# A change to a kernel

A Trainium2 kernel in raw Bass. Each change is traced through the code before it is run; then its result is given, and at the end why.

## The inputs

The reference program's inputs, by name, type and shape:

~~~text
x: float32 [64, 128, 256]
ctx_1024: float32 [64, 128, 256]
mask_BxS2_ik0: int32 [64, 128]
g_xattn: float32 [1]
g_ffn: float32 [1]
L0_xattn_Wq: float32 [256, 256]
L0_xattn_bq: float32 [256]
L0_xattn_Wk: float32 [256, 256]
L0_xattn_bk: float32 [256]
L0_xattn_Wv: float32 [256, 256]
L0_xattn_bv: float32 [256]
L0_ffn_Wg: float32 [8, 256]
L0_ffn_W1: float32 [8, 512, 256]
L0_ffn_W2: float32 [8, 256, 512]
L0_ffn_W3: float32 [8, 512, 256]
~~~

## The kernel

This version passes the check below. Parts that the changes do not touch are left out, as marked.

~~~python
from contextlib import ExitStack
import numpy as np
import concourse.bass as bass
from concourse import mybir
F32 = mybir.dt.float32
BF16 = mybir.dt.bfloat16
FP16 = mybir.dt.float16
F32R = mybir.dt.float32r
I32 = mybir.dt.int32
U32 = mybir.dt.uint32
ALU = mybir.AluOpType
ACT = mybir.ActivationFunctionType
AX_X = mybir.AxisListType.X
P = 128
D = 256
HEADS = 16
DH = 16
GB = 4
GT = GB * P
KD = D // P
VW = 32
EPS = 1e-5
# ... lines 23 to 26 left out
ROW = D + E
RG = 32
TILES = HEADS * RG // P
MASK_ROW, MAX_ROW = 1, RG - 1
A_K, B_K = RG - 1, RG
MAGIC = 1597463007.0
Q_SENT, K_SENT = 16 * 4, 16 * 5
LN_OPS = 16
ROUNDS = 10
DVE_CUTS, ACT_CUTS = 3, 3
# ... lines 37 to 42 stand in the diff
OT_AT = 2
R_AT, ST_AT = P, 2 * P
class Batch:
    def __init__(self, k, s, total):
# ... lines 47 to 52 left out
    def times(self, n, more=0):
        return self.k * (8 * n) + (self.s * n + more)
# ... lines 55 to 57 left out
    def tok(self):
# ... lines 59 to 65 left out
class Group:
    def __init__(self, k, p, total):
        self.k, self.p, self.total = k + p // 2, p % 2, total
    def on(self, n):
        return Group(self.k, self.p + n, self.total)
    @property
    def ok(self):
        return 0 <= 2 * self.k + self.p < self.total
    def times(self, n, more=0):
        return self.k * (2 * n) + (self.p * n + more)
    def turn(self, n, more=0):
        return self.k * n + more
    @property
    def tok(self):
        return self.k * (2 * GT) + self.p * GT
    @property
    def tile(self):
        return self.k * (2 * P) + self.p * P
def wait(eng, sem, value):
    if value > 0:
        eng.wait_ge(sem, value)
class Chain:
    def __init__(self, eng, sem, base=0):
        self.eng, self.sem, self.base, self.n = eng, sem, base, 0
    def link(self, ins):
        ins.then_inc(self.sem, 1)
        self.n += 1
        self.eng.wait_ge(self.sem, self.base + self.n)
def attention(nc, ctx, w, x, ctx_t, mask, g_x, wq, bq, wk, bk, wv, bv, wg_t, out, rows, scores_t,
              mask_bias):
    n_tok = x.shape[0]
    NB = n_tok // P
    NG = NB // GB
    def sb(name, shape, dt=F32):
        return ctx.enter_context(nc.sbuf_tensor(name, shape, dt))
    def sem(name):
        return ctx.enter_context(nc.semaphore(name))
    def bank(name, dt=F32):
        return ctx.enter_context(nc.psum_tensor(name, [P, 512], dt))
    ident = w["ident"]
    w_raw = [sb(f"w_raw_{i}", [P, KD, D]) for i in "kqv"]
    w_hi = [sb(f"w_hi_{i}", [P, KD, D], F32R) for i in "kqv"]
    w_lo = [sb(f"w_lo_{i}", [P, KD, D], F32R) for i in "kqv"]
    wg_sb = sb("wg_sb", [P, KD, GB, E])
    bq_sb, bk_sb = sb("bq_sb", [P, KD]), sb("bk_sb", [P, KD])
    bv_sb = sb("bv_sb", [P, D])
    gx_raw, gx = sb("gx_raw", [P, 1]), sb("gx", [P, 1])
    mask_nat = sb("mask_nat", [NB, P], I32)
    bias_nat = sb("bias_nat", [NB, P])
    x_in = [sb(f"x_in{p}", [P, GB, D]) for p in range(2)]
    c_t = sb("c_t", [P, KD, GT])
# ... lines 117 to 122 stand in the diff
    q_val, k_val = sb("q_val", [P, KD, GT]), sb("k_val", [P, KD, GT])
    q_st = [sb(f"q_st{p}", [P, TILES, GT]) for p in range(2)]
    k_st = [sb(f"k_st{p}", [P, TILES, GT]) for p in range(2)]
    v_aug = [sb(f"v_aug{p}", [P, GB, HEADS, VW]) for p in range(2)]
# ... lines 127 to 130 left out
    o_n_last = sb("o_n_last", [P, D])
    rden, rden_g, o_n = sb("rden", [P, HEADS]), sb("rden_g", [P, HEADS]), sb("o_n", [P, D])
    x_res = [sb(f"x_res{p}", [P, GB, D]) for p in range(2)]
    x2 = [sb(f"x2_{p}", [P, GB, D]) for p in range(2)]
    stats2 = sb("stats2", [P, 6])
    mv2 = [sb(f"mv2_{p}", [P, GB, 2]) for p in range(2)]
    v2, y2, t2 = sb("v2", [P, GB]), sb("y2", [P, GB]), sb("t2", [P, GB])
    nm2 = sb("nm2", [P, GB])
    v3, y3, t3, nm3 = sb("v3", [P, GB]), sb("y3", [P, GB]), sb("t3", [P, GB]), sb("nm3", [P, GB])
# ... lines 140 to 149 left out
    a_ps = [bank(f"a_ps{i}") for i in range(2)]
    b_ps = [bank(f"b_ps{i}") for i in range(2)]
    pv_ps = bank("pv_ps")
    f_ps = bank("f_ps")
    m_ps = bank("m_ps")
    o_ps = bank("o_ps")
    s_wq, s_wk, s_wv, s_misc = sem("s_wq"), sem("s_wk"), sem("s_wv"), sem("s_misc")
    s_ones, s_zero, s_rows1 = sem("s_ones"), sem("s_zero"), sem("s_rows1")
    s_bias, s_bias_st, s_gx = sem("s_bias"), sem("s_bias_st"), sem("s_gx")
# ... lines 159 to 162 left out
    s_mv1, s_ln1, s_xn = sem("s_mv1"), sem("s_ln1"), sem("s_xn")
    s_st1 = sem("s_st1")
    f_done = sem("f_done")
    f_free = [sem(f"f_free{i}") for i in range(2)]
    q_done, k_done = sem("q_done"), sem("k_done")
    s_q = [sem(f"s_q{p}") for p in range(2)]
    s_k = [sem(f"s_k{p}") for p in range(2)]
# ... lines 170 to 172 left out
    b_done, exp_done, pv_done, pv_out = sem("b_done"), sem("exp_done"), sem("pv_done"), sem("pv_out")
# ... lines 174 to 178 left out
    s_out = [sem(f"s_out{p}") for p in range(2)]
    s_row, s_scr, rm_done = w["s_row"], w["s_scr"], w["rm_done"]
    s_const, s_turn, s_same_ps, s_same = sem("s_const"), sem("s_turn"), sem("s_same_ps"), sem("s_same")
# ... lines 182 to 187 stand in the diff
    def steps(eng, step):
        for g in range(NG):
            for j in range(GB):
# ... lines 191 to 193 left out
    def group(n):
        return Group(n // 2, n % 2, NG)
    def first(g):
        return 2 * g.k + g.p == 0
    def at_last(b, g, j):
# ... lines 199 to 206 stand in the diff
            def load_const(dst, src, ready):
                sp.dma_start(dst, src).then_inc(ready, 16)
            def square(m):
                return m.rearrange("(k p) n -> p k n", p=P)
            def over_rows(v):
                return v.rearrange("(a n) -> a n", a=1).to_broadcast([P, v.shape[0]])
            def load_x(g):
                if g.ok:
                    wait(sp, s_xn, g.times(4, -4))
                    sp.dma_start(x_in[g.p][:], x[bass.ds(g.tok, GT), :].rearrange("(t p) d -> p t d", p=P)).then_inc(s_x[g.p], 16)
            def load_c(g):
                if g.ok:
                    wait(sp, cl_done, g.times(KD))
                    sp.dma_start(c_t[:], ctx_t[:, bass.ds(g.tok, GT)].rearrange("(k p) t -> p k t", p=P)).then_inc(s_c, 16)
            def load_mask(g):
                if g.ok:
                    wait(sp, f_free[1], g.times(4, -6))
                    sp.dma_start(mask_b[g.p][:], mask.rearrange("b (a s) -> a (b s)", a=1)[:, bass.ds(g.tok, GT)].to_broadcast([P, GT])).then_inc(s_mask[g.p], 16)
            def spread(st, val, m, s):
                return st[0:P:2, 2 * m + s, :], val[s:P:2, m, :]
            def stack_q(g):
                if not g.ok:
                    return
                wait(sp, b_done, g.times(16, -16))
                for m in range(KD):
                    sp.wait_ge(q_done, g.times(2, m + 1))
# ... lines 233 to 249 stand in the diff
                    sp.dma_start(x_res[g.p][:], x[bass.ds(g.tok, GT), :].rearrange("(t p) d -> p t d", p=P)).then_inc(s_res[g.p], 16)
            def max_rows(b):
                if b.ok:
                    sp.wait_ge(neg_done, b.times(1, 1))
                    sp.dma_start(q_st[b.group.p][MAX_ROW:P:RG, :, b.j * P:(b.j + 1) * P], neg_m[b.s % 2][:]).then_inc(s_m[b.s % 2], 16)
            def store_x2(g):
                if g.ok:
                    sp.wait_ge(x2_done, g.times(4, 4))
                    sp.dma_start(out[bass.ds(g.tok, GT), :].rearrange("(t p) d -> p t d", p=P), x2[g.p][:]).then_inc(s_out[g.p], 16)
            def store_rows(g):
                if g.ok:
                    sp.wait_ge(st_out, g.times(1, 1))
# ... lines 262 to 289 stand in the diff
                if b.j == 0:
                    if first(g):
                        load_c(g.on(2))
                        load_x(g.on(2))
                        load_mask(g.on(2))
# ... lines 295 to 298 left out
                if b.j == 2:
                    stack_q(g.on(1))
                    store_rows(g.on(-3))
                    load_x(g.on(3))
                if b.j == 3:
                    load_c(g.on(3))
                    load_mask(g.on(3))
# ... lines 306 to 310 left out
            for p in range(2):
                sp.wait_ge(s_out[p], 16 * (NG // 2))
            sp.wait_ge(s_rows1, 16 * 2)
# ... lines 314 to 326 stand in the diff
                for _ in range(3):
                    c.link(pool.tensor_tensor(t[:], y[:], y[:], ALU.mult))
                    c.link(pool.tensor_tensor(t[:], t[:], v[:], ALU.mult))
                    c.link(pool.tensor_scalar(t[:], t[:], -0.5, 1.5, ALU.mult, ALU.add))
                    c.link(pool.tensor_tensor(y[:], y[:], t[:], ALU.mult))
            def scales(c, mv, v, y, t, nm):
                rsqrt(c, mv[:, :, 1], v, y, t)
                c.link(pool.tensor_tensor(t[:], mv[:, :, 0], y[:], ALU.mult))
                c.link(pool.tensor_scalar(nm[:], t[:], -1.0, None, ALU.mult))
                assert c.n == LN_OPS
            def ln1(g):
# ... lines 338 to 344 stand in the diff
                    wait(pool, xn2_done, g.times(4))
                    scales(Chain(pool, ln2, g.times(LN_OPS)), mv2[g.p], v2, y2, t2, nm2)
            def context_lo(g):
                if g.ok:
                    wait(pool, f_done, g.times(8, -8))
# ... lines 350 to 352 left out
            def add_rows(b):
                if b.ok:
# ... lines 355 to 360 left out
                    pool.tensor_tensor(x2[g.p][:, b.j, :], o_n[:], x_res[g.p][:, b.j, :], ALU.add).then_inc(x2_done, 1)
            def search_consts():
                c = Chain(pool, s_turn)
# ... lines 364 to 367 left out
                                          pattern=[[E, GB]], channel_multiplier=-1))
                for i in range(CUTS):
                    pool.memset(nth[:, i:i + 1], i + 1.0).then_inc(s_const, 1)
# ... lines 371 to 378 stand in the diff
                add_rows(b.back(4))
                if b.j == 1:
                    ln1(g.on(2))
# ... lines 382 to 385 left out
                if at_last(b, 0, 0):
# ... lines 387 to 389 left out
            ln2_scales(group(NG - 2))
            add_rows(batch(NB - 3))
            add_rows(batch(NB - 2))
# ... lines 393 to 399 stand in the diff
                    act.activation(xn_hi[:, k, :], f_bank(g, k)[:], ACT.Copy).then_inc(xh_done, 1)
            def weights_hi(i, ready):
                act.wait_ge(ready, 32)
                act.activation(w_hi[i][:], w_raw[i][:], ACT.Copy).then_inc(wh_done, 1)
            def context_hi(g):
                if g.ok:
                    act.wait_ge(s_c, g.times(16, 16))
                    wait(act, f_done, g.times(8, -8))
                    for k in range(KD):
                        act.activation(c_hi[g.p][:, k, :], c_t[:, k, :], ACT.Copy).then_inc(ch_done, 1)
            def q_out(g, m):
                if g.ok:
                    f_wait(g, 4 + m)
# ... lines 413 to 424 stand in the diff
                        act.activation(xn[:, t, :], x_in[g.p][:, t, :], ACT.Identity, bias=nm1[:, t:t + 1],
                                       scale=y1[:, t:t + 1]).then_inc(s_xn, 1)
            def exp(b, q, ps=b_ps):
                if b.ok:
                    act.wait_ge(b_done, b.times(4, q + 1))
# ... lines 430 to 432 left out
                    act.activation(p_t[b.s % 2][:, 4 * r:4 * r + 4, :], ps[q % 2][:].rearrange("p (h s) -> p h s", s=P),
                                   ACT.Exp, scale=SCALE).then_inc(exp_done, 1)
            def negate(b):
                if b.ok:
                    act.wait_ge(mt_done, b.times(1, 1))
                    wait(act, s_m[b.s % 2], b.turn(2, 16))
                    act.activation(neg_m[b.s % 2][:], m_ps[0:HEADS, 0:P], ACT.Copy, scale=-1.0).then_inc(neg_done, 1)
            def pv_copy(b, ps=pv_ps):
                if b.ok:
                    act.wait_ge(pv_done, b.times(1, 1))
                    wait(act, ot_done, b.times(1, -1))
                    act.activation(o_t[b.s % 2][:], ps[:].rearrange("p (a s) -> p a s", s=P), ACT.Copy).then_inc(pv_out, 1)
            def normalise2(g, ts):
                if g.ok:
                    act.wait_ge(ln2, g.times(LN_OPS, LN_OPS))
                    wait(act, s_row[g.p], g.turn(16))
                    for t in ts:
                        act.activation(row[g.p][:, t, 0:D], x2[g.p][:, t, :], ACT.Identity, bias=nm2[:, t:t + 1],
                                       scale=y2[:, t:t + 1]).then_inc(xn2_done, 1)
            def xt2_copy(g, k, ps=pv_ps):
                if g.ok:
                    act.wait_ge(xt2_done, g.times(2, k + 1))
                    wait(act, r_done, g.times(1))
                    act.activation(xn2_t[:, k, :], ps[:], ACT.Copy).then_inc(xt2_out, 1)
            def router_out(g):
# ... lines 458 to 477 stand in the diff
                    xt2_copy(g.on(-3), b.j)
                exp(b.back(2), 0)
                negate(b.back(1))
                exp(b.back(2), 1)
                if b.j == 0:
                    if first(g):
# ... lines 484 to 497 left out
                    q_out(f, 0)
                    normalise2(g.on(-2), (0, 1))
                if b.j == 2:
# ... lines 501 to 506 stand in the diff
                for t in ts:
                    act.activation(row[1][:, t, 0:D], x2[1][:, t, :], ACT.Identity, bias=nm3[:, t:t + 1],
                                   scale=y3[:, t:t + 1]).then_inc(n_act, 1)
            def last_turned():
                act.wait_ge(xt_last, 1)
                act.wait_ge(r_done, NG - 1)
                act.activation(xn2_t[:, 0, :], pv_ps[:], ACT.Copy).then_inc(xo_act, 1)
# ... lines 514 to 516 left out
            xt2_copy(group(NG - 3), 1, f_ps)
# ... lines 518 to 521 left out
            for q in range(4):
                exp(batch(NB - 1), q, b_ps if q < 2 else a_ps)
            pv_copy(batch(NB - 2))
            pv_copy(batch(NB - 1), f_ps)
            normalise2(group(NG - 2), range(GB))
            xt2_copy(group(NG - 2), 0, b_ps[1])
            xt2_copy(group(NG - 2), 1, a_ps[1])
            last_rows((0, 2))
            router_out(group(NG - 2))
            last_turned()
            router_out(group(NG - 1))
            act.wait_ge(s_const, CUTS)
# ... lines 534 to 546 stand in the diff
                for t in ts:
                    dve.bn_aggr(mv1[:, t, :], stats1[:, t, :]).then_inc(s_mv1, 1)
            def weights_rest(i):
                dve.wait_ge(wh_done, i + 1)
                dve.tensor_tensor(w_lo[i][:], w_raw[i][:], w_hi[i][:].bitcast(F32), ALU.subtract).then_inc(wl_done, 1)
            def xn_rest(g, k):
                if g.ok:
                    dve.wait_ge(xh_done, g.times(2, k + 1))
# ... lines 555 to 577 stand in the diff
                if b.ok:
                    dve.wait_ge(a_done, b.times(4, q + 1))
                    if q == 0:
                        wait(dve, mt_done, b.times(1, -1))
                    dve.tensor_reduce(m_sb[b.s % 2][:, 4 * q:4 * q + 4], a_ps[q % 2][:].rearrange("p (h s) -> p h s", s=P),
                                      AX_X, ALU.max).then_inc(max_done, 1)
            def row_scores(g):
                if g.ok:
                    dve.wait_ge(st_done, g.times(1, 1))
                    dve.tensor_copy(row[g.p][:, :, D:ROW],
                                    m_ps[:, ST_AT:ST_AT + P].rearrange("p (t e) -> p t e", e=VW)[:, :, 0:E]).then_inc(st_out, 1)
# ... lines 589 to 594 left out
            def again():
                dve.wait_ge(w["s_id"], 2)
                dve.tensor_copy(expert_of[:].rearrange("p (n e) -> p n e", e=E),
                                ident[0:E, 0:E].unsqueeze(1).to_broadcast([E, CHUNKS, E])).then_inc(s_again, 1)
                dve.tensor_copy(row_of[:].rearrange("p (n e) -> p n e", e=VW),
                                ident[0:VW, 0:VW].unsqueeze(1).to_broadcast([VW, GB, VW])).then_inc(s_again, 1)
            def of_turns():
                dve.wait_ge(s_same_ps, 1)
                dve.tensor_copy(turn[:], m_ps[:, R_AT + P:R_AT + P + GB]).then_inc(s_same, 1)
                dve.tensor_copy(same[:], m_ps[:, R_AT:R_AT + P]).then_inc(s_same, 1)
                dve.tensor_scalar(same_act[:], m_ps[:, R_AT:R_AT + P], -0.5, 0.0, ALU.mult, ALU.add).then_inc(s_same, 1)
                dve.tensor_scalar(off_expert[:], m_ps[:, R_AT:R_AT + P], 1.0, BIG, ALU.subtract, ALU.mult).then_inc(s_same, 1)
            folds = [0]
            def fold(v0, v1, u):
# ... lines 609 to 611 left out
                if u == 0:
                    dve.tensor_scalar(to, by_turn[:, v0:v1, 0, :], turn[:, 0:1], 0.0, ALU.mult, ALU.add).then_inc(s_fold, 1)
                else:
                    dve.scalar_tensor_tensor(out=to, in0=by_turn[:, v0:v1, u, :], scalar=turn[:, u:u + 1], in1=to,
                                             op0=ALU.mult, op1=ALU.add).then_inc(s_fold, 1)
# ... lines 617 to 626 left out
            def first_cuts():
                c = Chain(dve, s_bound, 2)
                dve.tensor_scalar(low[0][:], own_ends[:, 1:2], -1.0, None, ALU.mult).then_inc(s_low, 1)
# ... lines 630 to 634 left out
                dve.tensor_scalar(cuts[:, 0:CUTS], nth[:], steps_[:, 0:1], low[0][:, 0:1], ALU.mult, ALU.add).then_inc(s_cut, 1)
                dve.tensor_copy(cuts[:, SLOTS - 1:SLOTS], low[0][:]).then_inc(s_top, 1)
            def divide(b, ps=o_ps):
# ... lines 638 to 642 left out
                dve.reciprocal(rden[:], o[:, :, DH]).then_inc(rd_done, 1)
            def scale_out(b, ps=o_ps, to=o_n):
# ... lines 645 to 647 left out
                dve.tensor_scalar(rden_g[:], rden[:], gx[:, 0:1], None, ALU.mult).then_inc(rg_done, 1)
# ... lines 649 to 651 left out
                o = ps[:].rearrange("p (h v) -> p h v", v=VW)
                dve.tensor_tensor(to[:].rearrange("p (h d) -> p h d", d=DH), o[:, :, 0:DH],
                                  rden_g[:].unsqueeze(2).to_broadcast([P, HEADS, DH]), ALU.mult).then_inc(ot_out, 1)
            def row_stats(b):
                if not b.ok:
                    return
                g = b.group
                dve.wait_ge(x2_done, b.times(1, 1))
                wait(dve, mv2_done, b.times(1))
                dve.bn_stats(stats2[:], x2[g.p][:, b.j, :]).then_inc(st2_done, 1)
# ... lines 662 to 688 stand in the diff
                    if first(b.group):
                        xn_rest(f, 0)
                    xn_rest(f, 1)
# ... lines 692 to 714 left out
                if at_last(b, 0, 1):
                    of_turns()
                for u in range(GB):
                    if at_last(b, NG - 1, u):
# ... lines 719 to 721 left out
            def add_last():
                b = batch(NB - 1)
                dve.wait_ge(ot_out, NB)
                dve.wait_ge(s_res[1], b.group.turn(16, 16))
# ... lines 726 to 741 stand in the diff
                    dve.tensor_scalar(row[1][:, t, 0:D], x2[1][:, t, :], y3[:, t:t + 1], nm3[:, t:t + 1], ALU.mult,
                                      ALU.add).then_inc(n_dve, 1)
            def last_turned():
                dve.wait_ge(xt_last, 2)
                dve.wait_ge(r_done, NG - 1)
                dve.tensor_copy(xn2_t[:, 1, :], o_ps[:]).then_inc(xo_dve, 1)
# ... lines 748 to 765 left out
            divide(batch(NB - 1), b_ps[0])
            scale_out(batch(NB - 1), b_ps[0], o_n_last)
# ... lines 768 to 773 left out
            last_turned()
            fold_last(2)
            first_cuts()
# ... lines 777 to 790 stand in the diff
                else:
                    pe.wait_ge(f_free[1 - i], g.times(4, (u - 1) // 2 + 1))
                if u < 2:
                    pe.wait_ge(s_xn, g.times(4, 4))
                    for t in range(GB):
                        mm = pe.transpose(ps[:, t * P:(t + 1) * P], xn[:, t, u * P:(u + 1) * P], ident[:])
                elif u < 6:
                    w_, hi, lo = (0, c_hi[g.p], c_lo[g.p]) if u < 4 else (1, xn_hi, xn_lo)
                    if first(g):
                        pe.wait_ge(wl_done, w_ + 1)
# ... lines 801 to 808 stand in the diff
                        mm = pe.matmul(ps[:], a[w_][:, k, cols], x_[:, k, :], start=(n == 0), stop=(n == len(passes_) - 1))
                else:
                    if first(g):
                        pe.wait_ge(wl_done, 3)
                    for t in range(2):
                        tok = slice((2 * (u - 6) + t) * P, (2 * (u - 6) + t + 1) * P)
                        passes_ = [(x_[g.p], a, k) for x_, a in ((c_hi, w_hi), (c_hi, w_lo), (c_lo, w_hi)) for k in range(KD)]
                        for n, (x_, a, k) in enumerate(passes_):
                            mm = pe.matmul(ps[:, t * D:(t + 1) * D], x_[:, k, tok], a[2][:, k, :], start=(n == 0), stop=(n == len(passes_) - 1))
                mm.then_inc(f_done, 1)
            def scores(b, x):
                back = b.back(2)
                if b.ok:
                    g = b.group
                    if x == 0 and b.j == 0:
                        pe.wait_ge(s_q[g.p], g.turn(Q_SENT, Q_SENT))
                        pe.wait_ge(s_k[g.p], g.turn(K_SENT, K_SENT))
# ... lines 826 to 830 left out
                for t in range(TILES):
                    for i in range(2):
                        if b.ok:
                            r, tok = RG * (2 * x + i), slice(b.j * P, (b.j + 1) * P)
# ... lines 835 to 839 left out
                    for i in range(2):
                        if back.ok:
                            r, tok = RG * (2 * (1 - x) + i), slice(back.j * P, (back.j + 1) * P)
# ... lines 843 to 845 left out
                            if t == TILES - 1:
                                mm.then_inc(b_done, 1)
            def values(b, q, back, ps=pv_ps):
                if not b.ok:
                    return
                if q == 0:
                    if b.j in (1, 2) and back.ok:
                        pe.wait_ge(xt2_out, back.times(2, b.j))
                    pe.wait_ge(f_free[1], b.group.times(4, 4))
                    pe.wait_ge(f_free[0], b.group.times(4, 4))
# ... lines 856 to 880 left out
            def scores_back(g, b):
                if g.ok:
                    pe.wait_ge(r_out, g.times(1, 1))
                    m_free(b)
                    pe.transpose(m_ps[:, ST_AT:ST_AT + P], scores_of(g), ident[:]).then_inc(st_done, 1)
            def turns(b):
                pe.wait_ge(s_turn, 3)
                pe.wait_ge(s_again, 2)
                pe.wait_ge(f_free[1], 4)
                m_free(b)
                pe.matmul(m_ps[:, R_AT:R_AT + P], expert_of[:], expert_of[:], start=True, stop=True)
                pe.matmul(m_ps[:, R_AT + P:R_AT + P + GB], row_of[:], in_turn[:], start=True, stop=True).then_inc(s_same_ps, 1)
# ... lines 893 to 897 left out
            def max_t(b):
                use, g = b.back(1), b.group.on(-3)
                if use.ok:
                    if use.k + use.s == 0:
                        pe.wait_ge(f_free[1], 4)
# ... lines 903 to 908 left out
                    pe.transpose(m_ps[0:HEADS, 0:P], m_sb[use.s % 2][:], ident[:]).then_inc(mt_done, 1)
# ... lines 910 to 927 left out
            def last_scores(b, x):
# ... lines 929 to 932 left out
                ps, p, tok = (b_ps, a_ps)[x], b.group.p, slice(b.j * P, (b.j + 1) * P)
                for t in range(TILES):
                    for i in range(2):
# ... lines 936 to 938 left out
                        if t == TILES - 1:
                            mm.then_inc(b_done, 1)
            def last_back():
                pe.wait_ge(pv_out, NB - 1)
                pe.wait_ge(ot_out, NB - 1)
                for t in range(GB):
                    pe.wait_ge((n_act, n_dve)[t % 2], t // 2 + 1)
                    for k, ps in enumerate((pv_ps, o_ps)):
                        mm = pe.transpose(ps[:, t * P:(t + 1) * P], row[1][:, t, k * P:(k + 1) * P], ident[:])
                        if t == GB - 1:
                            mm.then_inc(xt_last, 1)
            def last_router():
                pe.wait_ge(r_out, NG - 1)
                for k in range(KD):
                    pe.wait_ge((xo_act, xo_dve)[k], 1)
                    for t in range(GB):
# ... lines 955 to 967 stand in the diff
                    front(g.on(1), 0)
                front(g.on(1), 2 * b.j + 1)
                for q in range(4):
# ... lines 971 to 987 left out
            pe.wait_ge(f_free[0], 4 * NG)
            pe.wait_ge(f_free[1], 4 * NG)
# ... lines 990 to 1017 left out
def choose_and_run(nc, ctx, w, rows, scores_t, g_f, w1_t, w3_t, w2_t, out):
# ... lines 1019 to 1024 left out
    NG = n_tok // GT
# ... lines 1026 to 1031 left out
    def sb(name, shape, dt=F32):
        return ctx.enter_context(nc.sbuf_tensor(name, shape, dt))
    def sem(name):
        return ctx.enter_context(nc.semaphore(name))
# ... lines 1036 to 1056 left out
    before, tile_diff, from_last = sb("before", [TP, TP], FP16), sb("tile_diff", [TP, TP], FP16), sb("from_last", [TP, TP], FP16)
# ... lines 1058 to 1102 left out
    s_xg = [[sem(f"s_xg{p}_{h}") for h in range(HT)] for p in range(2)]
# ... lines 1104 to 1110 left out
    def sync(sp):
# ... lines 1112 to 1119 left out
        sp.dma_start(gf_raw[:], g_f.rearrange("(a n) -> a n", a=1).to_broadcast([P, 1])).then_inc(s_g, 16)
# ... lines 1121 to 1135 left out
    def gpsimd(pool):
# ... lines 1137 to 1150 left out
        c.link(pool.affine_select(out=less_half[:, 0:T], in_=less_half[:, 0:T], compare_op=ALU.is_ge, fill=0.0,
                                  base=T - 1, pattern=[[0, T]], channel_multiplier=-1))
        c.link(pool.affine_select(out=less_half[:, T:TP], in_=less_half[:, T:TP], compare_op=ALU.is_ge, fill=0.0,
                                  base=-T, pattern=[[0, T]], channel_multiplier=1))
        c.link(pool.affine_select(out=less_before[:], in_=less_half[:], compare_op=ALU.is_ge, fill=0.0, base=-1,
                                  pattern=[[1, TP]], channel_multiplier=-1))
        c.link(pool.tensor_scalar(before[:], less_before[:], -1.0, 0.0, ALU.mult, ALU.add))
        c.link(pool.memset(from_last[:], 0.0))
        c.link(pool.affine_select(out=from_last[:], in_=from_last[:], compare_op=ALU.not_equal, fill=1.0, base=1,
                                  pattern=[[-1, TP]], channel_multiplier=1))
        c.link(pool.memset(from_last[:, T:T + 1], 0.0))
        c.link(pool.memset(tile_diff[:], 0.0))
        c.link(pool.affine_select(out=tile_diff[:], in_=tile_diff[:], compare_op=ALU.not_equal, fill=1.0, base=0,
                                  pattern=[[-1, TP]], channel_multiplier=1))
# ... lines 1165 to 1173 left out
        def gather(e, halves):
# ... lines 1175 to 1181 left out
            for h in halves:
                pool.wait_ge(s_idx, HT * e + h + 1)
                for st in range(h * TT, (h + 1) * TT):
                    pool.indirect_dma_start(xg[e % 2][:, st, :], None, rows[:, :],
                                            bass.IndirectOffsetOnAxis(ap=idx[e % 2][:, st:st + 1], axis=0)).then_inc(s_xg[e % 2][h], 16)
        def add(e):
# ... lines 1188 to 1190 left out
            for st in range(ST):
                pool.wait_ge(y_out, ST * e + st + 1)
                pool.indirect_dma_start(out[:, :], bass.IndirectOffsetOnAxis(ap=idx_add[e % 2][:, st:st + 1], axis=0),
                                        y[st][:], None, compute_op=ALU.add).then_inc(s_add[st], 16)
# ... lines 1195 to 1201 left out
    def scalar(act):
# ... lines 1203 to 1211 left out
        def weights_hi(e, i):
            if e < E:
                act.wait_ge(s_w[e % 2], 48 * (e // 2) + 48)
                if i < 2:
                    wait(act, h3_done, HID * (e - 1))
                else:
                    wait(act, y_done, ST * (e - 1))
                act.activation(w_hi[e % 2][i][:], raw_w[e % 2][i][:], ACT.Copy).then_inc(w_hi_done, 1)
# ... lines 1220 to 1225 left out
        def weigh(e):
            if e < E:
                act.wait_ge(s_raw, e + 1)
                wait(act, s_wt, e)
                act.activation(e_s[:], raw_s[:], ACT.Exp, bias=neg_top[:, e:e + 1], accum_out=sum_s[:]).then_inc(s_es, 1)
# ... lines 1231 to 1239 left out
        def y_copy(e, st):
# ... lines 1241 to 1243 left out
            act.activation(y[st][:], y_ps[st % 2][:, 0:D], ACT.Copy, scale=weight[e % 2][:, st:st + 1]).then_inc(y_out, 1)
# ... lines 1245 to 1249 left out
        act.activation(gf[:], gf_raw[:], ACT.Tanh).then_inc(s_gf, 1)
# ... lines 1251 to 1271 left out
    def vector(dve):
# ... lines 1273 to 1278 left out
        def top(r):
# ... lines 1280 to 1286 left out
            if r == 2:
                dve.wait_ge(s_top, 3)
                dve.tensor_scalar(neg_top[:], top_all[:], -1.0, None, ALU.mult).then_inc(s_top, 1)
# ... lines 1290 to 1294 left out
        def next_base(r):
            if r == ROUNDS - 1:
                return
            if r > 0:
                dve.scalar_tensor_tensor(out=low[r % 2][:], in0=passes[:, r - 1:r], scalar=steps[:, r - 1:r], in1=low[1 - r % 2][:],
                                         op0=ALU.mult, op1=ALU.add).then_inc(s_low, 1)
                dve.wait_ge(s_low, r + 1)
            dve.tensor_scalar(base[:], nth[:], steps[:, r + 1:r + 2], low[r % 2][:, 0:1], ALU.mult, ALU.add).then_inc(s_base, 1)
        def decide(r):
# ... lines 1304 to 1307 left out
            if r < ROUNDS - 1:
                dve.wait_ge(s_base, r + 1)
                dve.scalar_tensor_tensor(out=cuts[:, CUTS * (r + 1):CUTS * (r + 2)], in0=steps[:, r:r + 1].to_broadcast([P, CUTS]),
                                         scalar=passes[:, r:r + 1], in1=base[:], op0=ALU.mult, op1=ALU.add).then_inc(s_cut, 1)
# ... lines 1312 to 1613 left out
    with nc.Block() as block:
        @block.sync
        def _(sp):
            sync(sp)
        @block.gpsimd
        def _(pool):
            gpsimd(pool)
        @block.scalar
        def _(act):
            scalar(act)
        @block.vector
        def _(dve):
            vector(dve)
        @block.tensor
        def _(pe):
            tensor(pe)
def build(nc, x, ctx_t, mask, g_x, g_f, wq, bq, wk, bk, wv, bv, wg_t, w1_t, w3_t, w2_t, out):
# ... lines 1631 to 1633 left out
    mask_bias = nc.dram_tensor("mask_scratch", (1, n_tok), F32, kind="Internal").ap()
    with ExitStack() as whole:
        w = {"ident": whole.enter_context(nc.sbuf_tensor("ident", [P, P], F32)),
             "sc": whole.enter_context(nc.sbuf_tensor("sc", [P, n_tok // CHUNKS], F32)),
             "rm": whole.enter_context(nc.sbuf_tensor("rm", [P, 2, n_tok // GT], F32)),
             "nth": whole.enter_context(nc.sbuf_tensor("nth", [P, CUTS], F32)),
             "powers": whole.enter_context(nc.sbuf_tensor("powers", [P, ROUNDS], F32)),
             "steps": whole.enter_context(nc.sbuf_tensor("steps", [P, ROUNDS], F32)),
             "cuts": whole.enter_context(nc.sbuf_tensor("cuts", [P, SLOTS], F32)),
             "low": [whole.enter_context(nc.sbuf_tensor(f"low{i}", [P, 1], F32)) for i in range(2)],
             "ends": whole.enter_context(nc.sbuf_tensor("ends", [P, 2], F32)),
             "same": whole.enter_context(nc.sbuf_tensor("same", [P, P], FP16)),
             "same_act": whole.enter_context(nc.sbuf_tensor("same_act", [P, P], FP16)),
             "xg": [whole.enter_context(nc.sbuf_tensor(f"xg{p}", [P, n_tok // E // P, ROW], F32)) for p in range(2)],
             "s_id": whole.enter_context(nc.semaphore("s_id")),
             "s_ends": whole.enter_context(nc.semaphore("s_ends")),
             "s_cut": whole.enter_context(nc.semaphore("s_cut")),
             "s_low": whole.enter_context(nc.semaphore("s_low")),
             "s_top": whole.enter_context(nc.semaphore("s_top")),
             "s_sign": whole.enter_context(nc.semaphore("s_sign")),
             "s_scr": whole.enter_context(nc.semaphore("s_scr")),
             "s_row": [whole.enter_context(nc.semaphore(f"s_row{p}")) for p in range(2)],
             "rm_done": whole.enter_context(nc.semaphore("rm_done")),
# ... lines 1657 to 1700 left out
~~~

## The check

Each version is built for the chip and then run in the instruction-level simulator with its race detector on. The run must end, and the outputs must be finite and agree with the reference within bounds. A version can fail by a data race, a semaphore race, a deadlock, NaN or inf, wrong values, a read of memory that it has not written, or a refusal by the build. The simulator fills memory that was never written with NaN and refuses most reads of bytes that still belong to an earlier tile.

## Change 1, to the kernel above

~~~diff
--- before.py
+++ after.py
@@ -37,6 +37,7 @@
 CUTS = DVE_CUTS + ACT_CUTS
 SLOTS = CUTS * ROUNDS + 2
 SEEN = 14
+WARM = 20
 LAST_OPS = 12
 CHUNKS = P // E
 BIG = 1e30
@@ -117,6 +118,7 @@
     c_hi = [sb(f"c_hi{p}", [P, KD, GT], F32R) for p in range(2)]
     c_lo = [sb(f"c_lo{p}", [P, KD, GT], F32R) for p in range(2)]
     mask_b = [sb(f"mask_b{p}", [P, GT], I32) for p in range(2)]
+    warm = sb("warm", [P, 512], BF16)
     stats1, mv1 = sb("stats1", [P, GB, 6]), sb("mv1", [P, GB, 2])
     v1, y1, t1, nm1 = sb("v1", [P, GB]), sb("y1", [P, GB]), sb("t1", [P, GB]), sb("nm1", [P, GB])
     xn, xn_hi, xn_lo = sb("xn", [P, GB, D]), sb("xn_hi", [P, KD, GT], F32R), sb("xn_lo", [P, KD, GT], F32R)
@@ -182,6 +184,7 @@
     s_fold, s_ends, s_bcast, s_bound, s_low = sem("s_fold"), w["s_ends"], sem("s_bcast"), sem("s_bound"), w["s_low"]
     s_cut, s_top = w["s_cut"], w["s_top"]
     s_again, rg_done = sem("s_again"), sem("rg_done")
+    s_warm, s_ln0, s_vones = sem("s_warm"), sem("s_ln0"), sem("s_vones")
     ln2_last, n_act, n_dve = sem("ln2_last"), sem("n_act"), sem("n_dve")
     xt_last, xo_act, xo_dve = sem("xt_last"), sem("xo_act"), sem("xo_dve")
     expert_of, row_of = sb("expert_of", [E, P]), sb("row_of", [VW, P])
@@ -199,8 +202,12 @@
         return 2 * b.group.k + b.group.p == g and b.j == j
     def scores_of(g):
         return scores_all[:, bass.ds(g.tile, P)]
-    def f_bank(g, i):
-        return m_ps if i == 1 and first(g) else f_ps
+    def f_bank(g, u):
+        if first(g):
+            return (f_ps, m_ps, a_ps[0], a_ps[1], b_ps[0], b_ps[1], pv_ps, o_ps)[u]
+        return f_ps
+    def f_place(g, u):
+        return (2, 3, 0, 1, 4, 5, 6, 7)[u] if first(g) else u
     with nc.Block() as block:
         @block.sync
         def _(sp):
@@ -233,17 +240,20 @@
                     for s in range(2):
                         to, from_ = spread(q_st[g.p], q_val, m, s)
                         sp.dma_start(to, from_).then_inc(s_q[g.p], 16)
+            def mask_row(g):
+                wait(sp, b_done, g.times(16, -16))
+                sp.dma_start(k_st[g.p][MASK_ROW:P:RG, :, :],
+                             mask_bias[0:1, bass.ds(g.tok, GT)].unsqueeze(1).to_broadcast([P // RG, TILES, GT])).then_inc(s_k[g.p], 16)
             def stack_k(g):
                 if not g.ok:
                     return
-                wait(sp, b_done, g.times(16, -16))
+                if not first(g):
+                    mask_row(g)
                 for m in range(KD):
                     sp.wait_ge(k_done, g.times(2, m + 1))
                     for s in range(2):
                         to, from_ = spread(k_st[g.p], k_val, m, s)
                         sp.dma_start(to, from_).then_inc(s_k[g.p], 16)
-                sp.dma_start(k_st[g.p][MASK_ROW:P:RG, :, :],
-                             mask_bias[0:1, bass.ds(g.tok, GT)].unsqueeze(1).to_broadcast([P // RG, TILES, GT])).then_inc(s_k[g.p], 16)
             def residual(g):
                 if g.ok:
                     wait(sp, x2_done, g.times(4, -4))
@@ -262,28 +272,23 @@
                     sp.dma_start(rows[bass.ds(g.tok, GT), :].rearrange("(t p) d -> p t d", p=P), row[g.p]).then_inc(s_row[g.p], 16)
             load_x(Group(0, 0, NG))
             load_c(Group(0, 0, NG))
+            load_const(mask_nat[:], mask, s_misc)
+            load_x(Group(0, 1, NG))
             load_mask(Group(0, 0, NG))
-            load_const(w_raw[0][:], square(wk), s_wk)
-            load_const(bk_sb[:], bk, s_wk)
-            load_const(mask_nat[:], mask, s_misc)
-            load_const(w_raw[1][:], square(wq), s_wq)
-            load_const(bq_sb[:], bq, s_wq)
-            load_const(w_raw[2][:], square(wv), s_wv)
-            load_const(bv_sb[:], over_rows(bv), s_wv)
-            load_x(Group(0, 1, NG))
-            sp.wait_ge(s_bias, 1)
-            sp.dma_start(mask_bias.rearrange("a (b s) -> (a b) s", s=P), bias_nat[:]).then_inc(s_bias_st, 16)
-            sp.wait_ge(s_bias_st, 16)
             sp.wait_ge(s_ones, 4)
             for p in range(2):
                 load_const(k_st[p][MAX_ROW:P:RG, :, :], q_st[p][MAX_ROW:P:RG, :, :], s_rows1)
+            sp.wait_ge(s_bias, 1)
+            sp.dma_start(mask_bias.rearrange("a (b s) -> (a b) s", s=P), bias_nat[:]).then_inc(s_bias_st, 16)
+            load_c(Group(0, 1, NG))
+            sp.wait_ge(s_bias_st, 16)
+            mask_row(Group(0, 0, NG))
             stack_k(Group(0, 0, NG))
+            stack_q(Group(0, 0, NG))
+            load_mask(Group(0, 1, NG))
+            load_const(gx_raw[:], over_rows(g_x), s_misc)
             for u in range(GB):
                 load_const(wg_sb[:, :, u, :], square(wg_t), s_misc)
-            load_const(gx_raw[:], over_rows(g_x), s_misc)
-            load_c(Group(0, 1, NG))
-            load_mask(Group(0, 1, NG))
-            stack_q(Group(0, 0, NG))
             def step(sp, b):
                 g = b.group
                 max_rows(b.back(1))
@@ -314,13 +319,12 @@
         @block.gpsimd
         def _(pool):
             for p in range(2):
-                pool.memset(v_aug[p][:], 0.0).then_inc(s_zero, 1)
-            for p in range(2):
                 pool.memset(k_st[p][:], 0.0).then_inc(s_ones, 1)
             pool.memset(ident[:], 0.0).then_inc(w["s_id"], 1)
             pool.wait_ge(w["s_id"], 1)
             pool.affine_select(out=ident[:], in_=ident[:], compare_op=ALU.not_equal, fill=1.0, base=0,
                                pattern=[[-1, P]], channel_multiplier=1).then_inc(w["s_id"], 1)
+            pool.memset(v_aug[0][:], 0.0).then_inc(s_zero, 1)
             def rsqrt(c, var, v, y, t):
                 c.link(pool.tensor_scalar(v[:], var, EPS, None, ALU.add))
                 c.link(pool.tensor_scalar(y[:].bitcast(I32), v[:].bitcast(I32), -0.5, MAGIC, ALU.mult, ALU.add))
@@ -338,7 +342,7 @@
                 if g.ok:
                     pool.wait_ge(s_mv1, g.times(4, 4))
                     wait(pool, s_xn, g.times(4))
-                    scales(Chain(pool, s_ln1, g.times(LN_OPS)), mv1, v1, y1, t1, nm1)
+                    scales(Chain(pool, s_ln1, g.times(LN_OPS, -LN_OPS)), mv1, v1, y1, t1, nm1)
             def ln2_scales(g):
                 if g.ok:
                     pool.wait_ge(mv2_done, g.times(4, 4))
@@ -371,8 +375,8 @@
                 for r in range(ROUNDS):
                     pool.memset(powers[:, r:r + 1], (1.0 + 2.0 ** -20) / float(CUTS + 1) ** (r + 1)).then_inc(s_const, 1)
             context_lo(Group(0, 0, NG))
-            ln1(Group(0, 0, NG))
             ln1(Group(0, 1, NG))
+            pool.memset(v_aug[1][:], 0.0).then_inc(s_zero, 1)
             context_lo(Group(0, 1, NG))
             def step(pool, b):
                 g = b.group
@@ -393,7 +397,7 @@
         @block.scalar
         def _(act):
             def f_wait(g, u):
-                act.wait_ge(f_done, g.times(8, u + 1))
+                act.wait_ge(f_done, g.times(8, f_place(g, u) + 1))
             def xn_t_out(g, k):
                 if g.ok:
                     f_wait(g, k)
@@ -413,12 +417,15 @@
                     if m == 0:
                         last = g.on(-1)
                         wait(act, s_q[last.p], last.turn(Q_SENT, Q_SENT))
-                    act.activation(q_val[:, m, :], f_bank(g, m)[:], ACT.Identity, bias=bq_sb[:, m:m + 1]).then_inc(f_free[m], 1)
+                    act.activation(q_val[:, m, :], f_bank(g, 4 + m)[:], ACT.Identity, bias=bq_sb[:, m:m + 1]).then_inc(f_free[m], 1)
                     act.wait_ge(f_free[m], g.times(4, 3))
                     act.sem_inc(q_done, 1)
             def normalise(g, ts):
                 if g.ok:
-                    act.wait_ge(s_ln1, g.times(LN_OPS, LN_OPS))
+                    if first(g):
+                        act.wait_ge(s_ln0, LAST_OPS)
+                    else:
+                        act.wait_ge(s_ln1, g.times(LN_OPS))
                     wait(act, f_done, g.times(8, -6))
                     act.wait_ge(s_x[g.p], g.turn(16, 16))
                     for t in ts:
@@ -458,20 +465,24 @@
                 if g.ok:
                     act.wait_ge(r_done, g.times(1, 1))
                     act.activation(scores_of(g), m_ps[:, R_AT:R_AT + P], ACT.Copy).then_inc(r_out, 1)
+            def load_weights(i, m, bias, v):
+                act.dma_start(w_raw[i][:], m.rearrange("(k p) n -> p k n", p=P)).then_inc((s_wk, s_wq, s_wv)[i], 16)
+                act.dma_start(bias[:], v).then_inc((s_wk, s_wq, s_wv)[i], 16)
+            load_weights(0, wk, bk_sb, bk)
+            load_weights(1, wq, bq_sb, bq)
+            load_weights(2, wv, bv_sb, bv.rearrange("(a n) -> a n", a=1).to_broadcast([P, D]))
             g = Group(0, 0, NG)
             context_hi(g)
             weights_hi(0, s_wk)
+            weights_hi(1, s_wq)
             normalise(g, range(GB))
-            weights_hi(1, s_wq)
             weights_hi(2, s_wv)
             for k in range(KD):
                 xn_t_out(g, k)
+            normalise(Group(0, 1, NG), range(GB))
             for m in range(KD):
                 q_out(g, m)
-            normalise(Group(0, 1, NG), range(GB))
             context_hi(Group(0, 1, NG))
-            act.wait_ge(s_misc, 16 * 6)
-            act.activation(gx[:], gx_raw[:], ACT.Tanh).then_inc(s_gx, 1)
             def step(act, b):
                 g, f = b.group, b.group.on(1)
                 if b.j < 2:
@@ -501,6 +512,9 @@
                     normalise(g.on(2), range(GB))
                 if b.j == 3:
                     xn_t_out(g.on(2), 0)
+                if at_last(b, 0, 2):
+                    act.wait_ge(s_misc, 16 * 6)
+                    act.activation(gx[:], gx_raw[:], ACT.Tanh).then_inc(s_gx, 1)
             def last_rows(ts):
                 act.wait_ge(ln2_last, LAST_OPS)
                 act.wait_ge(s_row[1], group(NG - 1).turn(16))
@@ -534,13 +548,14 @@
             act.activation(sign_junk[:], nth[:], ACT.Sign).then_inc(w["s_sign"], 1)
         @block.vector
         def _(dve):
+            dve.memset(warm[:], 0.0).then_inc(s_warm, 1)
             for p in range(2):
                 dve.memset(q_st[p][:], 1.0).then_inc(s_ones, 1)
             def stats(g, ts):
                 if not g.ok:
                     return
                 dve.wait_ge(s_x[g.p], g.turn(16, 16))
-                wait(dve, s_ln1, g.times(LN_OPS))
+                wait(dve, s_ln1, g.times(LN_OPS, -LN_OPS))
                 for t in ts:
                     dve.bn_stats(stats1[:, t, :], x_in[g.p][:, t, :]).then_inc(s_st1, 1)
                 dve.wait_ge(s_st1, g.times(4, ts[-1] + 1))
@@ -555,23 +570,25 @@
                     dve.tensor_tensor(xn_lo[:, k, :], f_bank(g, k)[:], xn_hi[:, k, :].bitcast(F32), ALU.subtract).then_inc(f_free[k], 1)
             def make_k(g, m):
                 if g.ok:
-                    dve.wait_ge(f_done, g.times(8, 3 + m))
+                    dve.wait_ge(f_done, g.times(8, f_place(g, 2 + m) + 1))
                     dve.wait_ge(s_mask[g.p], g.turn(16, 16))
                     if m == 0:
                         last = g.on(-1)
                         wait(dve, s_k[last.p], last.turn(K_SENT, K_SENT))
-                    dve.scalar_tensor_tensor(out=k_val[:, m, :], in0=f_bank(g, m)[:], scalar=bk_sb[:, m:m + 1],
+                    dve.scalar_tensor_tensor(out=k_val[:, m, :], in0=f_bank(g, 2 + m)[:], scalar=bk_sb[:, m:m + 1],
                                              in1=mask_b[g.p][:], op0=ALU.add, op1=ALU.mult).then_inc(f_free[m], 1)
-                    dve.wait_ge(f_free[m], g.times(4, 2))
+                    dve.wait_ge(f_free[m], g.times(4, 1 if first(g) else 2))
                     dve.sem_inc(k_done, 1)
             def make_v(g, i):
                 if g.ok:
                     dve.wait_ge(f_done, g.times(8, 7 + i))
+                    if first(g):
+                        dve.wait_ge(q_done, i + 1)
                     if i == 0:
                         wait(dve, pv_done, g.times(4, -4))
                     for t in range(2):
                         ins = dve.tensor_tensor(v_aug[g.p][:, 2 * i + t, :, 0:DH],
-                                                f_bank(g, i)[:, t * D:(t + 1) * D].rearrange("p (h d) -> p h d", d=DH),
+                                                f_bank(g, 6 + i)[:, t * D:(t + 1) * D].rearrange("p (h d) -> p h d", d=DH),
                                                 bv_sb[:].rearrange("p (h d) -> p h d", d=DH), ALU.add)
                     ins.then_inc(f_free[i], 1)
             def maximum(b, q):
@@ -662,27 +679,41 @@
                 dve.wait_ge(st2_done, b.times(1, 1))
                 wait(dve, ln2, g.times(LN_OPS, -LN_OPS))
                 dve.bn_aggr(mv2[g.p][:, b.j, :], stats2[:]).then_inc(mv2_done, 1)
+            def scales_of(c, mean, var, v, y, t, nm):
+                c.link(dve.tensor_scalar(v[:], var, EPS, None, ALU.add))
+                c.link(dve.tensor_scalar(y[:].bitcast(I32), v[:].bitcast(I32), -0.5, MAGIC, ALU.mult, ALU.add))
+                for _ in range(3):
+                    c.link(dve.tensor_tensor(t[:], y[:], y[:], ALU.mult))
+                    c.link(dve.scalar_tensor_tensor(out=t[:], in0=t[:], scalar=-0.5, in1=v[:], op0=ALU.mult, op1=ALU.mult))
+                    c.link(dve.scalar_tensor_tensor(out=y[:], in0=t[:], scalar=1.5, in1=y[:], op0=ALU.add, op1=ALU.mult))
+                c.link(dve.scalar_tensor_tensor(out=nm[:], in0=mean, scalar=-1.0, in1=y[:], op0=ALU.mult, op1=ALU.mult))
+                assert c.n == LAST_OPS
+            def v_ones(p):
+                dve.wait_ge(s_zero, p + 1)
+                dve.memset(v_aug[p][:, :, :, DH:DH + 1], 1.0).then_inc(s_vones, 1)
             g = Group(0, 0, NG)
             stats(g, range(GB))
-            dve.wait_ge(s_zero, 2)
-            for p in range(2):
-                dve.memset(v_aug[p][:, :, :, DH:DH + 1], 1.0).then_inc(s_zero, 1)
+            dve.wait_ge(s_mv1, GB)
+            scales_of(Chain(dve, s_ln0), mv1[:, :, 0], mv1[:, :, 1], v1, y1, t1, nm1)
             dve.wait_ge(s_misc, 16)
             dve.tensor_scalar(bias_nat[:], mask_nat[:], -1.0, MASKED, ALU.add, ALU.mult).then_inc(s_bias, 1)
             weights_rest(0)
-            for k in range(KD):
-                xn_rest(g, k)
+            stats(Group(0, 1, NG), range(GB))
             weights_rest(1)
             for m in range(KD):
                 make_k(g, m)
+            for k in range(KD):
+                xn_rest(g, k)
             weights_rest(2)
+            v_ones(0)
             dve.wait_ge(s_wv, 32)
             for i in range(2):
                 make_v(g, i)
-            stats(Group(0, 1, NG), range(GB))
-            dve.wait_ge(s_gx, 1)
+            v_ones(1)
             def step(dve, b):
                 f = b.group.on(1)
+                if at_last(b, 1, 0):
+                    dve.wait_ge(s_gx, 1)
                 maximum(b, 0)
                 maximum(b, 1)
                 if b.j == 0:
@@ -726,16 +757,7 @@
                 dve.tensor_tensor(x2[1][:, b.j, :], o_n_last[:], x_res[1][:, b.j, :], ALU.add).then_inc(x2_done, 1)
             def last_scales():
                 dve.wait_ge(mv2_done, NB)
-                c = Chain(dve, ln2_last)
-                mean, var = mv2[1][:, :, 0], mv2[1][:, :, 1]
-                c.link(dve.tensor_scalar(v3[:], var, EPS, None, ALU.add))
-                c.link(dve.tensor_scalar(y3[:].bitcast(I32), v3[:].bitcast(I32), -0.5, MAGIC, ALU.mult, ALU.add))
-                for _ in range(3):
-                    c.link(dve.tensor_tensor(t3[:], y3[:], y3[:], ALU.mult))
-                    c.link(dve.scalar_tensor_tensor(out=t3[:], in0=t3[:], scalar=-0.5, in1=v3[:], op0=ALU.mult, op1=ALU.mult))
-                    c.link(dve.scalar_tensor_tensor(out=y3[:], in0=t3[:], scalar=1.5, in1=y3[:], op0=ALU.add, op1=ALU.mult))
-                c.link(dve.scalar_tensor_tensor(out=nm3[:], in0=mean, scalar=-1.0, in1=y3[:], op0=ALU.mult, op1=ALU.mult))
-                assert c.n == LAST_OPS
+                scales_of(Chain(dve, ln2_last), mv2[1][:, :, 0], mv2[1][:, :, 1], v3, y3, t3, nm3)
             def last_rows(ts):
                 dve.wait_ge(s_row[1], group(NG - 1).turn(16))
                 for t in ts:
@@ -777,14 +799,13 @@
             fold_last(3)
         @block.tensor
         def _(pe):
-            pe.wait_ge(w["s_id"], 2)
             def front(g, u):
                 if not g.ok:
                     return
                 i = u % 2
-                ps = f_bank(g, i)
+                ps = f_bank(g, u)
                 if first(g):
-                    wait(pe, f_free[i], u // 2)
+                    pass
                 elif u == 0:
                     wait(pe, f_free[0], g.times(4))
                     wait(pe, f_free[1], g.times(4))
@@ -801,8 +822,9 @@
                     if u < 4:
                         pe.wait_ge(cl_done, g.times(KD, KD))
                     else:
-                        pe.wait_ge(f_free[0], g.times(4, 1))
-                        pe.wait_ge(f_free[1], g.times(4, 1))
+                        turned = 2 if first(g) else 1
+                        pe.wait_ge(f_free[0], g.times(4, turned))
+                        pe.wait_ge(f_free[1], g.times(4, turned))
                     cols = slice(i * P, (i + 1) * P)
                     passes_ = [(a, x_, k) for a, x_ in ((w_hi, hi), (w_lo, hi), (w_hi, lo)) for k in range(KD)]
                     for n, (a, x_, k) in enumerate(passes_):
@@ -955,13 +977,21 @@
                         mm = pe.matmul(m_ps[VW * t:VW * (t + 1), R_AT:R_AT + P], wg_sb[:, k, :, :].rearrange("p u e -> p (u e)"), xn2_t[:, k, t * P:(t + 1) * P],
                                        start=(k == 0), stop=(k == KD - 1))
                 mm.then_inc(r_done, 1)
-            for u in range(8):
+            pe.wait_ge(s_warm, 1)
+            for n in range(WARM):
+                pe.matmul(pv_ps[:], warm[:, 0:P], warm[:], start=True, stop=True)
+            for u in (2, 3, 0, 1, 4, 5, 6, 7):
+                if u == 0:
+                    pe.wait_ge(w["s_id"], 2)
                 front(Group(0, 0, NG), u)
             pe.wait_ge(s_rows1, 16 * 2)
-            pe.wait_ge(s_zero, 4)
-            pe.wait_ge(s_misc, 16 * 6)
+            pe.wait_ge(s_vones, 1)
             def step(pe, b):
                 g = b.group
+                if at_last(b, 1, 3):
+                    pe.wait_ge(s_vones, 2)
+                if at_last(b, 3, 0):
+                    pe.wait_ge(s_misc, 16 * 6)
                 scores(b, 0)
                 max_t(b)
                 if b.j == 0 and first(g):
~~~

### Trace

1. Hunks, in order.
 - `WARM = 20`; new SBUF tile `warm` [P,512] BF16; three new semaphores `s_warm`, `s_ln0`, `s_vones`.
 - `f_bank` spreads group 0's eight front units over f, m, a0, a1, b0, b1, pv, o; `f_place` maps a unit to its issue place.
 - SP: `mask_row` is split out of `stack_k`; the prologue loads are reordered and the weights leave SP.
 - Pool: the `v_aug` memsets move; group 0's `ln1` goes; the `s_ln1` base drops by 16.
 - ACT: `f_wait` uses `f_place`; it loads the weights; `normalise` waits `s_ln0` or `s_ln1`; `gx` moves to step (0,2).
 - DVE: `warm` memset, `scales_of`, `v_ones`, new order with `make_k` before `xn_rest`, a `q_done` wait in `make_v`, and the `s_gx` wait at step (1,0).
 - PE: no `f_free` wait for group 0, warm matmuls, order 2,3,0,1,4..7, and later `s_vones` and `s_misc` waits.

2. Places against counts. PE increments `f_done` in the order u=2,3,0,1,4,5,6,7. `make_k(0,m)` waits 1 and 2. `xn_t_out(0,k)` waits 3 and 4. `q_out` waits 5 and 6, and `make_v` waits 7 and 8. Each matches its own unit, and for later groups `f_place` returns u.

3. Does `normalise(Group(0,1))` overwrite `xn` too early? It waits `f_done` at `g.times(8, -6)` = 2, which now means units 2 and 3, not the transposes that read `xn`. However, the call now follows `xn_t_out(g, k)` on ACT, whose waits reach `f_done >= 4`. The transposes are done by then.

4. `f_free` in group 0. The order per index is `make_k` (1), `xn_rest` (2), `q_out` (3), `make_v` (4). `make_k` waits 1, matching `1 if first(g) else 2`. PE's unit 4 waits `turned` = 2 on both, so `xn_lo` is ready. `q_out` waits 3. Could `make_v` supply that 3 first, now that PE runs unit 6 without a free bank? `dve.wait_ge(q_done, i + 1)` holds it until ACT has passed its own wait.

5. Release of the borrowed banks.
 - a0 and a1 are read by `make_k`. Scores of batch 0 wait `s_k` at 80, and four of its five DMAs follow `k_done`.
 - b0 and b1 are read by `q_out`; the `s_q` wait at 64 follows `q_done`.
 - pv and o are read by `make_v`; `values` waits 4 on both `f_free`.
 - m is read by ACT, then by DVE after `xh_done`; `max_t` and `turns` wait `f_free[1]` at 4.
 - f is reused by `front(g1, 0)`, which waits 4 on both.
 No bank has two engines on it in group 0: the Trainium skill says even two readers collide, and `xn_rest` waits `xh_done` before reading the bank ACT copied.

6. Warm matmuls. `warm` is set by `dve.memset` and PE waits `s_warm`. They are bf16, N=512, one full fp32 bank, each with `start=True`. Unit 6 writes `pv_ps` later on the same engine; the Trainium skill states that matmuls complete in program order. Unit 6 also begins each half with `start`, so no warm sum remains.

7. LayerNorm statistics. Chain length in `scales_of`: 2 + 9 + 1 = 12 = `LAST_OPS`, so `s_ln0 >= 12` is reachable. DVE waits `s_mv1 >= 4` before reading `mv1`. `stats(g1)` waits `s_ln1` at 16-16 = 0, so it has no wait; the only reader of the old `mv1` is the finished DVE chain, each link waited. Pool's `ln1(g1)` writes `y1`/`nm1` after `s_mv1 >= 8` and `s_xn >= 4`, so group 0's ACT reads are over. Its base is 0 and `normalise(g1)` waits 16. Group 2: `stats` waits 16, the Pool base is 16, `normalise` waits 32. Consistent.

8. `s_misc` partial wait. DVE waits 16 for `mask_nat`, while five other DMAs share the semaphore. Those are issued after `stack_k` and `stack_q`, which wait `k_done`, incremented by DVE only after its `s_misc` wait. No other increment can meet the 16, and all six give 96.

9. Mask row. For g0 the bias DMA is waited (`s_bias_st` 16) before `mask_row`, and `s_ones >= 4` covers the memset. `s_k` still gets 5 × 16 = `K_SENT`. For g2, could the early increment of `s_k[0]` meet `make_k(g1)`'s wait at 80? SP must first finish `stack_k(g1)`, which waits g1's `k_done`, after that DVE wait. Ordered.

10. `load_mask(g2)` waits `f_free[1] >= 2`. In group 0 `make_k(1)` is now the first increment, so 2 covers both `mask_b[0]` reads.

11. Weights on ACT. Each semaphore takes two DMAs of 16 and is waited at 32. `bk_sb` reaches DVE through `wh_done`; `bv_sb` through `s_wv >= 32`. ACT is a legal HWDGE issuer.

12. `v_aug`. Pool increments `s_zero` once per buffer; `v_ones(p)` waits p+1; PE waits `s_vones` 1, then 2 at (1,3). The `xt2_out` wait for `b.j in (1, 2)` suggests `values` runs three batches back, so batch 4 falls at step 7 = (1,3). In any case `values` waits `f_free` at 8 for group 1, whose `make_v` follows `v_ones(1)` on DVE.

13. `gx` and `wg_sb`. ACT computes `gx` at (0,2); DVE waits at step 4. The DVE step lines that call `scale_out` are left out. Values of batch 0 at step 3 and `add_rows(b.back(4))` fit a first use at step 4. The router handles `g.on(-3)`, so `wg_sb` is first needed at group 3, where PE waits 96.

14. Cycles. PE 2,3 need `wl_done` 1 and `cl_done` 2. DVE needs `s_x`, the mask and `wh_done` 1. ACT `normalise(g0)` needs only `s_ln0`; `normalise(g1)` needs Pool `ln1(g1)`, fed by DVE `stats(g1)`, which precedes `make_k` and needs only the early `load_x`. Then `q_out` frees `make_v`. SP's `load_c(g1)` needs `cl_done` 2, and ACT's `context_hi(g1)` needs that load. No loop appears.

15. Space. `warm` adds 1 KiB per partition and three semaphores; the totals cannot be formed from the printed lines.

16. No fault was found. The riskiest access is `normalise(g1)` overwriting `xn`, closed by `xn_t_out` preceding it; next is `make_v`'s increment, closed by the `q_done` wait. Left over are the hidden `scale_out` step and the space totals. The forecast is that it passes.

Verdict before the run: it passes the check (chance of passing: 80 in 100).

### Result

The version passed the check. It also gave the right result on a Trainium2 chip.

## Why change 1 passed

A near version failed with a semaphore race:

~~~text
SemaphoreRace: DVE (I-3629) increments semaphore 135:f_free0 from 3 to 4 and is not ordered after Activation (I-1996)'s wait for it >= 3, which can be met by Activation (I-1994) (incremented it to 3) and also by this update: on hardware the wait may pass after either.
~~~

From that version to this one:

~~~diff
--- before.py
+++ after.py
@@ -583,4 +583,6 @@
                 if g.ok:
                     dve.wait_ge(f_done, g.times(8, 7 + i))
+                    if first(g):
+                        dve.wait_ge(q_done, i + 1)
                     if i == 0:
                         wait(dve, pv_done, g.times(4, -4))
~~~

The place most easily broken is the count on `f_free`. Group 0 adds to each index in the order `make_k` 1, `xn_rest` 2, `q_out` 3, `make_v` 4, and ACT signals `q_done` after `act.wait_ge(f_free[m], g.times(4, 3))`.

The kernel before the change protected this on PE: `wait(pe, f_free[i], u // 2)` held unit 6 until 3, so `make_v` followed ACT's increment. The change gives group 0 eight banks and replaces that wait with `pass`. Unit 6 then needs no third increment.

The line that keeps it right is `dve.wait_ge(q_done, i + 1)`: ACT adds to `q_done` only after its wait has passed, so the fourth increment follows it.

The near version lacks only that `if first(g):` pair. Its message says DVE (I-3629) takes `f_free0` from 3 to 4 without being ordered after Activation (I-1996)'s wait for 3, which this update can also meet. If the DVE update came before ACT's own, ACT could signal `q_done` before `q_val` is written, and `stack_q` could send bytes of `q_val` that are not yet written (not run).

The rule comes from the message: a wait that one increment is meant to meet must not also be satisfiable by another increment that is ordered neither after the wait nor after the increments that the wait counts. The code supplies the order.

The trace in hindsight. Step 4 decided it: it asked whether `make_v` could supply the 3 and closed on `q_done`, the line the near version lacks.

Step 1's "no `f_free` wait for group 0" is false: units 4 and 5 still wait `turned` = 2 on both. Step 5's "No bank has two engines on it in group 0" is false: `f_ps` and `m_ps` are written by PE and read by ACT, then DVE, in order. Step 14's "needs only `s_ln0`" is false: `normalise` also waits `s_x[0]` at 16, behind `context_hi` and two `weights_hi` calls. Its "needs only the early `load_x`" leaves out the DVE waits on `s_misc` and `wh_done` that stand before `stats(Group(0, 1, NG), range(GB))`. Step 1's "the weights leave SP" holds for `w_raw` only: SP still loads `wg_sb`. Step 8 says that `stack_k` and `stack_q` wait `k_done`, but `stack_q` waits `q_done`; the `k_done` wait in `stack_k` alone carries its argument.

Steps 12 and 13 inferred left-out step lines; step 9's later `stack_k` calls are also unprinted. The pass settles the build's space and these timings for the simulator; the chip run gave the right result.

To carry over. When a change drops a producer's bank-free wait because units get separate banks, check each counted wait on that semaphore: a later engine's increment may now arrive early, and needs an order after the wait or after the increments that the wait counts.
